# A change to a kernel

A Trainium2 kernel in raw Bass. Each change is traced through the code before it is run; then its result is given, and at the end why.

## The inputs

The reference program's inputs, by name, type and shape:

~~~text
x: float32 [6250, 512]
src: int32 [100000]
dst: int32 [100000]
node_vec1: float32 [6250, 1]
L0_gnn_W1: float32 [512, 8]
L0_gnn_b1: float32 [8]
L0_gnn_gamma: float32 [8]
L0_gnn_beta: float32 [8]
L0_gnn_W2: float32 [8, 512]
L0_gnn_b2: float32 [512]
L0_ffn_w_gate: float32 [1408, 512]
L0_ffn_w_up: float32 [1408, 512]
L0_ffn_w_down: float32 [512, 1408]
L1_gnn_alpha: float32 []
L1_gnn_W: float32 [512, 512]
L1_gnn_b: float32 [512]
L1_ffn_switch_w: float32 [16, 512]
L1_ffn_switch_b: float32 [16]
L1_ffn_expert_w: float32 [16, 512, 512]
L1_ffn_expert_b: float32 [16, 512]
~~~

## The kernel

This version passes the check below. Parts that the changes do not touch are left out, as marked.

~~~python
import concourse.bass as bass
from concourse import mybir
from contextlib import ExitStack
F32 = mybir.dt.float32
F32R = mybir.dt.float32r
BF16 = mybir.dt.bfloat16
F16 = mybir.dt.float16
I32 = mybir.dt.int32
I16 = mybir.dt.int16
U32 = mybir.dt.uint32
ALU = mybir.AluOpType
ACT = mybir.ActivationFunctionType
AX = mybir.AxisListType.X
ds = bass.ds
P = 128
N = 6250
D = 512
DK = D // P
NT = -(-N // P)
# ... lines 20 to 22 left out
EB = 7
EP = 112
C = EB * EP
U = 20
COLS = 4
V = 8
VS = 4
CU = -(-C // U)
CV = C // V
CX = C + U - 1
BY_U = -(-(1 << 16) // U)
assert all(n * BY_U >> 16 == n // U for n in range(C + 2 * U))
Q = 4
CQ = C // Q
FAR = NT * P
H = 8
H3 = 3 * H
HX = 32
F = 1408
FB = F // P
# ... lines 43 to 50 left out
class Steps:
    def __init__(self, eng, sem):
        self.eng, self.sem, self.n, self.i, self.per = eng, sem, 0, None, 0
    def body(self, i, per, first=0):
        self.i, self.per, self.start, self.k = i - first, per, self.n, 0
    def end(self, times):
        assert self.k == self.per, (self.k, self.per)
        self.n, self.i = self.start + times * self.per, None
    def step(self, ins):
        ins.then_inc(self.sem, 1)
        if self.i is None:
            self.n += 1
            self.eng.wait_ge(self.sem, self.n)
        else:
            self.k += 1
            self.eng.wait_ge(self.sem, self.i * self.per + (self.start + self.k))
def bc(ap, shape):
    return ap.to_broadcast(list(shape))
# ... lines 69 to 98 stand in the diff
def chunk_at(nc, first, b, k, size):
    at = nc.s_assert_within(first + b * U + k, 0, CX - size, skip_runtime_bounds_check_because=
                            "first + units * U <= CX, as block A computes the ranges")
    return ds(at, size)
def build_unit(nc, dve, t, ranges, dstT, tiota, onehot, msg, rest, mstage, split, ready, used, msg_ready):
    c0, units, rows, before = tile_range(dve, ranges, t, (0, 1, 2, 3))
    with dve.Fori(0, units) as b:
        dve.wait_ge(msg_ready, rows + b * (U // VS))
        dve.wait_ge(used, before + b + 1)
        at = chunk_at(nc, c0, b, 0, U)
        hi, mid, lo = (mstage[:, :, j * H:(j + 1) * H] for j in range(3))
        nc.vector.tensor_copy(hi, msg[:, at, :]).then_inc(split, 1)
        dve.wait_ge(split, (before + b) * 3 + 1)
        nc.vector.tensor_tensor(rest[:], msg[:, at, :], hi, ALU.subtract).then_inc(split, 1)
        dve.wait_ge(split, (before + b) * 3 + 2)
        nc.vector.tensor_copy(mid, rest[:]).then_inc(split, 1)
        dve.wait_ge(split, (before + b) * 3 + 3)
        nc.vector.tensor_tensor(lo, rest[:], mid, ALU.subtract)
        nc.vector.tensor_tensor(onehot[:], bc(tiota[:].unsqueeze(1), (P, U, P)),
                                bc(dstT[:, at].unsqueeze(2), (P, U, P)), ALU.is_equal).then_inc(ready, 1)
        dve.wait_ge(ready, before + b + 1)
def sum_rows(nc, pe, t, ranges, mstage, identb, zerob, acc, onehot, ready, used):
    units, before = tile_range(pe, ranges, t, (1, 3))
    nc.tensor.matmul(acc, identb[:], zerob[:, 0:H3], start=True, stop=False)
    with pe.Fori(0, units) as b:
        pe.wait_ge(ready, before + b + 1)
        for k in range(U):
            last = nc.tensor.matmul(acc, onehot[:, k, :], mstage[:, k, :], start=False, stop=False)
        last.then_inc(used, 1)
    return nc.tensor.matmul(acc, identb[:], zerob[:, 0:H3], start=False, stop=True)
def sum_columns(nc, pe, t, ranges, own, mstage, identb, zerob, acc, onehot, ready, used):
    units, before = tile_range(pe, ranges, t, (1, 3))
    for j in range(COLS):
        nc.tensor.matmul(acc[j * HX:(j + 1) * HX, :], own if j == 0 else zerob[:], identb[:], start=True, stop=False)
    with pe.Fori(0, units) as b:
        pe.wait_ge(ready, before + b + 1)
        for k in range(U):
            j = k % COLS
            last = nc.tensor.matmul(acc[j * HX:j * HX + H3, :], mstage[:, k, :], onehot[:, k, :], start=False, stop=False)
        last.then_inc(used, 1)
    for j in range(COLS):
        last = nc.tensor.matmul(acc[j * HX:(j + 1) * HX, :], zerob[:], identb[:], start=False, stop=True)
    return last
GROUPS = ((0, 1, 2, 3), (4, 5, 6))
def groups(loop, part):
# ... lines 144 to 166 left out
    def group(i, g, after, before):
        def beside(*place):
            if before is not None:
                run(behind.get(place, ()), *before)
            if after is not None:
                run(ahead.get(place, ()), *after)
# ... lines 173 to 181 left out
    for place in sorted(ahead):
        run(ahead[place], 0, 0)
# ... lines 184 to 192 left out
    for place in sorted(behind):
        run(behind[place], G - 1, 1)
# ... lines 195 to 205 left out
def program(nc, x, src, dst, node_vec, W1, b1, gamma, beta, W2, b2, w_gate, w_up, w_down,
            alpha, Wg, bg, switch_w, switch_b, expert_w, expert_b, out):
    with ExitStack() as whole:
        def sb(ctx, name, shape, dt):
            return ctx.enter_context(nc.sbuf_tensor(name, shape, dt))
        def pb(ctx, name, shape, dt):
            return ctx.enter_context(nc.psum_tensor(name, shape, dt))
        stage_sems = []
        def sem(name):
            stage_sems.append(nc.alloc_semaphore(name=name))
            return stage_sems[-1]
# ... lines 217 to 222 left out
        whole.enter_context(nc.allow_non_contiguous_dma(reason="small vectors and tables"))
        extremes = dram("extremes", (2, C), F32)
        units_row = dram("units_row", (1, 3, CQ), I32)
        lasts = dram("lasts", (1, NT), F32)
        expert_rows = dram("expert_rows", (SLOTS + P, D), F32)
        y_rows = dram("y_rows", (SLOTS, D), F32)
        z_rows = dram("z_rows", (NT * P, D), F32)
        hid1_rows = dram("hid1_rows", (NT * P, H), F32)
        hid2_rows = dram("hid2_rows", (NT * P, H), F32)
        x2_rows = dram("x2_rows", (NT * P, D), F32)
        xn2_rows = dram("xn2_rows", (NT * P, 2 * D), F16)
        wd_rows = dram("wd_rows", (FB, P, 2, D), F32)
# ... lines 235 to 249 stand in the diff
            "span var std degs degs_std fence span_ps spanr row_ps ranges pool hid1 stored ".split())}
        x_in = [sem(f"a_x_in{k}") for k in range(G)]
        with ExitStack() as ctx:
            src_em = sb(ctx, "src_em", [EP, EB * P], I32)
            dst_em = sb(ctx, "dst_em", [EP, EB * P], I32)
            src_f = sb(ctx, "src_f", [EP, EB * P], F32)
            dst_f = sb(ctx, "dst_f", [EP, EB * P], F32)
            hi_i = sb(ctx, "hi_i", [EP, EB * P], I32)
            hi_f = sb(ctx, "hi_f", [EP, EB, P], F32)
            lohi_i = sb(ctx, "lohi_i", [P, 3, C], I32)
            lo_f = sb(ctx, "lo_f", [P, C], F32)
            hiT_f = sb(ctx, "hiT_f", [P, C], F32)
# ... lines 262 to 267 left out
            rowi = sb(ctx, "rowi", [1, 3, NT], I32)
            w1 = sb(ctx, "w1", [P, DK, H], F32)
# ... lines 270 to 273 left out
            var = sb(ctx, "var", [P, G], F32)
# ... lines 275 to 280 left out
            h1 = sb(ctx, "h1", [P, NT, H], F32)
            HU = 14
            HG = C // (G * HU)
# ... lines 284 to 289 left out
            block = ctx.enter_context(nc.Block())
            @block.sync
            def _(sp):
# ... lines 293 to 302 left out
                with sp.Fori(1, G - 1) as i:
# ... lines 304 to 315 left out
                sp.dma_start(hid1_rows.rearrange("(t p) f -> p t f", p=P), hid[:]).then_inc(s["stored"], 16)
                sp.wait_ge(s["stored"], 16)
            @block.gpsimd
            def _(pool):
# ... lines 320 to 332 left out
                nc.gpsimd.memset(dstT[:, C:CX], FAR).then_inc(s["const"], 1)
            @block.vector
            def _(dve):
# ... lines 336 to 403 left out
                with dve.Fori(0, G) as i:
# ... lines 405 to 410 left out
                    dve.sem_inc(s["fence"], 1)
# ... lines 412 to 415 left out
                    nc.vector.tensor_copy(sig[:, 0:1], var[:, 0:1]).then_inc(s["var"], 1)
                    for m in range(2):
                        histogram(i, m)
                    dve.wait_ge(s["std"], i + 1)
# ... lines 420 to 437 left out
            def _(act):
# ... lines 439 to 443 left out
                with act.Fori(0, G) as i:
                    act.wait_ge(s["var"], i + 1)
                    nc.scalar.activation(rs[:, :, 0], var[:], ACT.Sqrt).then_inc(s["std"], 1)
# ... lines 447 to 457 left out
                    nc.scalar.copy(h1[:, ds(i * G, G), :].rearrange("p a b -> p (a b)"), pH[:, 0:G * H]).then_inc(s["h_used"], 1)
# ... lines 459 to 461 left out
            def _(pe):
# ... lines 463 to 484 left out
                def layer1(i, k):
# ... lines 486 to 488 left out
                    for c in range(DK):
                        last = nc.tensor.matmul(pH[:, k * H:(k + 1) * H], xT[:, k % 2, c * P:(c + 1) * P], w1[:, c, :],
# ... lines 491 to 498 left out
                with pe.Fori(0, G) as i:
# ... lines 500 to 505 left out
                        layer1(i, k)
                        if k % 2 == 0:
                            histogram(i, 2 + k // 2)
                    for m in range(2 + -(-G // 2), HG):
                        histogram(i, m)
                nc.tensor.matmul(pD[:, 0:NT], identb[:], zeros[:], start=False, stop=True).then_inc(s["hist"], 1)
        ffn = whole.enter_context(ExitStack())
        wgu = [sb(ffn, f"wgu_{n}", [P, 2 * FB, DK, P], F32R) for n in ("hi", "lo")]
        msg = sb(ffn, "msg", [P, CX, H], F32)
        onehot = sb(ffn, "onehot", [P, U, P], BF16)
# ... lines 516 to 530 stand in the diff
            wdraw = sb(ctx, "wdraw", [P, FB, P], F32)
            wdq = sb(ctx, "wdq", [P, 2, FB, P], F32)
            wdT = sb(ctx, "wdT", [P, 2, FB, P], F32R)
            sc = sb(ctx, "sc", [P, 3, FB], F32)
            vec = sb(ctx, "vec", [P, 3, H], F32)
            agg = sb(ctx, "agg", [P, NT, H], F32)
            sq = sb(ctx, "sq", [P, NT, H], F32)
            mean = sb(ctx, "mean", [P, NT], F32)
            var = sb(ctx, "bvar", [P, NT], F32)
            rstd = sb(ctx, "rstd", [P, NT], F32)
            nw = sb(ctx, "bnw", [P, NT], F32)
            rest = sb(ctx, "rest", [P, 2, NT * H], F32)
            sig = sb(ctx, "bsig", [P, 1], F32)
            zeros = sb(ctx, "zeros", [P, D], F32)
            units = sb(ctx, "units", [1, 3, CQ], I32)
            ext = sb(ctx, "ext", [1, 2, C], F32)
            ur = sb(ctx, "ur", [1, 5, CQ], F32)
            tr = sb(ctx, "tr", [1, 6, NT], F32)
            ti = sb(ctx, "ti", [1, 2, NT], I32)
# ... lines 550 to 552 left out
            block = ctx.enter_context(nc.Block())
            @block.sync
            def _(sp):
                sp.wait_ge(s["zero"], 1)
                with sp.Fori(0, (SLOTS + P) // P) as i:
                    sp.dma_start(expert_rows[ds(i * P, P), :], zeros[:]).then_inc(s["zeroed"], 16)
                rest_rows = (SLOTS + P) % P
                sp.dma_start(expert_rows[SLOTS + P - rest_rows:SLOTS + P, :], zeros[0:rest_rows, :]).then_inc(s["zeroed"], 16)
                sp.dma_start(ext[0:1, :, :], extremes.rearrange("(a m) c -> a m c", a=1)).then_inc(s["ext_in"], 16)
                sp.dma_start(tr[0:1, 0, :], lasts).then_inc(s["ext_in"], 16)
                for j, v in enumerate((b1, gamma, beta)):
                    sp.dma_start(vec[:, j, :], v.partition_broadcast(P)).then_inc(s["small_in"], 16)
                with sp.Fori(0, FB) as i:
                    for j, w in enumerate((w_gate, w_up)):
                        wait_alone(sp, s["wq"], i * 2 + (j + 1), s["fence_sp"])
                        sp.dma_start(wraw[:, j, :, :].rearrange("p a b -> p (a b)"), w[ds(i * P, P), :]).then_inc(w_in[j], 16)
                with sp.Fori(0, DK) as i:
                    wait_alone(sp, s["d_wq"], i + 1, s["fence_sp"])
                    sp.dma_start(wdraw[:].rearrange("p a b -> p (a b)"), w_down[ds(i * P, P), :]).then_inc(wd_in, 16)
                    wait_alone(sp, s["d_lo"], (i + 1) * 3 + 1, s["fence_sp"])
                    for j in range(2):
                        sp.dma_start(wd_rows[:, :, j, ds(i * P, P)].rearrange("b f o -> f b o"),
                                     wdT[:, j, :, :].bitcast(F32)).then_inc(s["d_out"], 16)
                    wait_alone(sp, s["d_out"], (i + 1) * 32, s["fence_sp"])
                sp.wait_ge(s["tables"], 1)
                sp.dma_start(units_row, units[:]).then_inc(s["tables_out"], 16)
                sp.wait_ge(s["tables_out"], 16)
                sp.wait_ge(s["zeroed"], ((SLOTS + P) // P + 1) * 16)
                sp.wait_ge(s["hid2"], 1)
                sp.dma_start(hid2_rows.rearrange("(t p) f -> p t f", p=P), hid[:]).then_inc(s["stored"], 16)
# ... lines 583 to 590 stand in the diff
                own = Steps(dve, s["dve"])
                own.step(nc.vector.memset(zeros[:], 0.0))
                dve.sem_inc(s["zero"], 1)
                dve.sem_inc(s["wq"], 2)
                dve.sem_inc(s["d_wq"], 1)
                def quantize(w, q, n):
                    full = (P, n, P)
                    scale, over, under = (sc[:, j, 0:n] for j in range(3))
                    own.step(nc.vector.tensor_reduce(scale, w, AX, ALU.add, apply_absolute_value=True))
                    own.step(nc.vector.tensor_scalar(scale, scale, 1.0 / P, EPS, ALU.mult, ALU.add))
# ... lines 601 to 606 left out
                with dve.Fori(0, FB) as i:
                    own.body(i, 14)
                    for j in range(2):
                        dve.wait_ge(w_in[j], (i + 1) * 16)
                        quantize(wraw[:, j], [wq[:, j, 0], wq[:, j, 1]], DK).then_inc(s["wq"], 1)
                        dve.wait_ge(s["wq"], i * 2 + (j + 3))
                    for j in range(2):
                        dve.wait_ge(s["hi"], i * 2 + (j + 1))
                        at = wgu[1][:, ds(i + j * FB, 1)].rearrange("p a b c -> p (a b) c")
                        hi = wgu[0][:, ds(i + j * FB, 1)].rearrange("p a b c -> p (a b) c").bitcast(F32)
                        nc.vector.tensor_tensor(at, pW[j][:], hi, ALU.subtract).then_inc(s["lo_done"], 1)
                own.end(FB)
                with dve.Fori(0, DK) as i:
                    own.body(i, 7)
                    dve.wait_ge(wd_in, (i + 1) * 16)
                    quantize(wdraw[:], [wdq[:, 0], wdq[:, 1]], FB).then_inc(s["d_wq"], 1)
                    dve.wait_ge(s["d_wq"], i + 2)
                    for m in range(3):
                        g = slice(4 * m, min(4 * m + 4, FB))
                        dve.wait_ge(s["d_hi"], i * 3 + (m + 1))
                        nc.vector.tensor_tensor(wdT[:, 1, g, :], pW[m % 2][:, 0:g.stop - g.start, :],
                                                wdT[:, 0, g, :].bitcast(F32), ALU.subtract).then_inc(s["d_lo"], 1)
                own.end(DK)
                dve.wait_ge(s["ext_in"], 32)
# ... lines 631 to 642 left out
                dve.sem_inc(s["tables"], 1)
                own.step(nc.vector.tensor_copy(tiota[:], iota[:]))
                with dve.Fori(0, NT) as t:
                    own.body(t, 1)
                    build_unit(nc, dve, t, ranges, dstT, tiota, onehot, msg, mrest, mstage, s["split"], s["onehot"], s["used"], s["msg"])
                    dve.wait_ge(s["agg"], t + 1)
                    own.step(nc.vector.tensor_scalar_add(tiota[:], tiota[:], float(P)))
                    nc.vector.tensor_reduce(agg[:, ds(t, 1), :].rearrange("p a b -> p (a b)"),
                                            acc.rearrange("p (a f) -> p f a", f=H), AX, ALU.add).then_inc(s["agg_used"], 1)
                own.end(NT)
                dve.wait_ge(s["agg_used"], NT + 1)
                dve.wait_ge(s["small_in"], 48)
                full = (P, NT, H)
# ... lines 656 to 659 left out
                tt(agg[:], agg[:], hid[:], ALU.add)
                tt(agg[:], agg[:], per_node(dinv), ALU.mult)
                tt(agg[:], agg[:], b1_, ALU.add)
                own.step(nc.vector.tensor_reduce(mean[:], agg[:], AX, ALU.add))
                own.step(nc.vector.tensor_scalar_mul(mean[:], mean[:], 1.0 / H))
                tt(agg[:], agg[:], per_node(mean), ALU.subtract)
                tt(sq[:], agg[:], agg[:], ALU.mult)
                own.step(nc.vector.tensor_reduce(var[:], sq[:], AX, ALU.add))
                own.step(nc.vector.tensor_scalar(var[:], var[:], 1.0 / H, EPS, ALU.mult, ALU.add))
                nc.vector.memset(sig[:], 0.0).then_inc(s["var"], 1)
                dve.wait_ge(s["std"], 1)
                newton(nc, own, rstd[:], var[:], nw[:])
                tt(agg[:], agg[:], per_node(rstd), ALU.mult)
                tt(agg[:], agg[:], gamma_, ALU.mult)
                tt(agg[:], agg[:], beta_, ALU.add)
                own.step(nc.vector.tensor_scalar_max(agg[:], agg[:], 0.0))
                tt(hid[:], agg[:], per_node(dinv), ALU.mult)
                dve.sem_inc(s["hid2"], 1)
                own.step(nc.vector.memset(own3[:], 0.0))
                split3(nc, own, own3, hid, rest)
                for j in range(3):
                    own.step(nc.vector.tensor_copy(own3[:, :, H3 + j], degroot[:]))
                    if j < 2:
                        own.step(nc.vector.tensor_tensor(degroot[:], degroot[:], own3[:, :, H3 + j], ALU.subtract))
            @block.scalar
            def _(act):
                with act.Fori(0, FB) as i:
                    for j in range(2):
                        act.wait_ge(s["ps"], i * 2 + (j + 1))
                        nc.scalar.copy(wgu[0][:, ds(i + j * FB, 1)].rearrange("p a b c -> p (a b) c"), pW[j][:]).then_inc(s["hi"], 1)
                with act.Fori(0, DK) as i:
                    act.wait_ge(s["d_wq"], i + 2)
                    for m in range(3):
                        g = slice(4 * m, min(4 * m + 4, FB))
                        act.wait_ge(s["d_ps"], i * 3 + (m + 1))
                        nc.scalar.copy(wdT[:, 0, g, :], pW[m % 2][:, 0:g.stop - g.start, :]).then_inc(s["d_hi"], 1)
                act.wait_ge(s["var"], 1)
                nc.scalar.activation(rstd[:], var[:], ACT.Sqrt).then_inc(s["std"], 1)
            @block.tensor
            def _(pe):
                pe.sem_inc(s["used"], 1)
                pe.sem_inc(s["agg_used"], 1)
                pe.sem_inc(s["lo_done"], 2)
                with pe.Fori(0, FB) as i:
                    for j in range(2):
                        pe.wait_ge(s["wq"], i * 2 + (j + 3))
                        pe.wait_ge(s["lo_done"], i * 2 + (j + 1))
                        for k in range(DK):
                            last = nc.tensor.transpose(pW[j][:, k, :], wq[:, j, 0, k, :], ident[:])
                        last.then_inc(s["ps"], 1)
                pe.wait_ge(s["lo_done"], 2 * FB + 2)
                pe.sem_inc(s["d_lo"], 1)
                with pe.Fori(0, DK) as i:
                    pe.wait_ge(s["d_wq"], i + 2)
                    for m in range(3):
                        pe.wait_ge(s["d_lo"], i * 3 + (1 if m < 2 else 2))
                        for k in range(4 * m, min(4 * m + 4, FB)):
                            last = nc.tensor.transpose(pW[m % 2][:, k - 4 * m, :], wdq[:, 0, k, :], ident[:])
                        last.then_inc(s["d_ps"], 1)
                with pe.Fori(0, NT) as t:
                    pe.wait_ge(s["agg_used"], t + 1)
                    sum_rows(nc, pe, t, ranges, mstage, identb, zerob, acc, onehot,
# ... lines 722 to 731 stand in the diff
        wd_in = [sem(f"c_wd_in{j}") for j in range(2)]
        with ExitStack() as ctx:
            xr = sb(ctx, "xr", [P, G, D], F32)
            xn = sb(ctx, "xn", [P, 2, D], F32)
            xT = [sb(ctx, f"xT{g}", [P, 2, DK, len(ks) * P], F32R) for g, ks in enumerate(GROUPS)]
            hT = sb(ctx, "hT", [P, 2, 2, 4 * P], F32R)
            sil = sb(ctx, "sil", [P, 4 * P], F32)
            wd = sb(ctx, "wd", [P, 2, 2, D], F32R)
            w2b = sb(ctx, "w2b", [P, D], F32)
            own_rows = sb(ctx, "own_rows", [P, 4, HX], BF16)
# ... lines 742 to 754 left out
            aggT = sb(ctx, "aggT", [P, 4, P], F32)
            st = part("statistics", 4, 6)
            mv = part("mean and variance", 2, 4, 2)
            var = part("variance", 2, 4)
# ... lines 759 to 762 left out
            pA = pb(ctx, "pAc", [P, 512], F32)
            pB = pb(ctx, "pB", [P, DK, P], F32)
            pB_flat = pB[:].rearrange("p a b -> p (a b)")
            acc = pA[:, 0:P]
            block = ctx.enter_context(nc.Block())
            SMALL_IN = (3 * COLS + 3 + 2) * 16
            def before_tile(eng, name, i, k, n):
                if not isinstance(i, int) or i * G + k >= n:
                    eng.wait_ge(s[name], i * G + (k - n + 1))
            def steps_before(i, g, f):
# ... lines 773 to 779 stand in the diff
                def load_x(i, k):
                    last = isinstance(i, int) and i * G + k == NT - 1
                    rows = LAST if last else P
                    sp.dma_start(xr[0:rows, k, :], x[ds((i * G + k) * P, rows), :]).then_inc(x_in[k], 16)
                full = (NT - 1) * P
                sp.wait_ge(s["nv_clear"], 1)
                for j in range(COLS):
                    for m in range(3):
                        at = j * HX + m * H
                        sp.dma_start(w2b[at:at + H, :], W2).then_inc(s["small_in"], 16)
                for m in range(3):
                    sp.dma_start(w2b[H3 + m:H3 + m + 1, :], b2.rearrange("(a n) -> a n", a=1)).then_inc(s["small_in"], 16)
                sp.dma_start(nv[:, 0:NT - 1], node_vec[0:full, :].rearrange("(t p) a -> p (t a)", p=P)).then_inc(s["small_in"], 16)
                sp.dma_start(nv[0:LAST, NT - 1:NT], node_vec[full:N, :]).then_inc(s["small_in"], 16)
                for k in range(G):
                    load_x(0, k)
                def gate(i, g, f):
                    step, slot = steps_before(i, g, f), (g * FB + f) % 2
                    wait_alone(sp, s["down"], step + 1, s["fence_sp"])
                    sp.dma_start(wd[:, slot, :, :].bitcast(F32), wd_rows[f]).then_inc(wd_in[slot], 16)
                def rows(i, k, j):
                    T = i * G + k
                    wait_alone(sp, s["x2"], T + 2, s["fence_sp"])
                    sp.dma_start(x2_rows[ds(T * P, P), :], xr[:, k, :]).then_inc(x2_out[k], 16)
                    wait_alone(sp, s["row_lo"], T + 2, s["fence_sp"])
                    sp.dma_start(xn2_rows[ds(T * P, P), :], pair[:].rearrange("p a b -> p (a b)")).then_inc(row_out, 16)
                    wait_alone(sp, row_out, T * 16 + 16, s["fence_sp"])
                    sp.sem_inc(s["row_stored"], 1)
                    if not isinstance(i, int) or i < G - 1:
                        wait_alone(sp, x2_out[k], (i + 1) * 16, s["fence_sp"])
                        load_x(i + 1, k)
                groups(sp.Fori, Part(gate=gate, rows=rows))
# ... lines 812 to 814 left out
            def _(pe):
                for n in ("used", "silu", "hmul", "xT_lo"):
                    pe.sem_inc(s[n], 1)
                pe.sem_inc(s["down"], 2)
                pe.wait_ge(s["small_in"], SMALL_IN)
                def sums(i, k, j):
                    T = i * G + k
                    wait_alone(pe, s["own_rows"], T + 1, s["fence_pe"])
                    if not (isinstance(i, int) and i == 0 and k == 0):
                        wait_alone(pe, s["aggT"], T, s["fence_pe"])
                    sum_columns(nc, pe, T, ranges, own_rows[:, j, :], mstage, identb, zerob, acc, onehot,
                                s["onehot"], s["used"]).then_inc(s["agg"], 1)
                def layer1(i, k, j):
                    T = i * G + k
                    wait_alone(pe, s["relu"] if j else s["xT_lo"], T if j else T + 1, s["fence_pe"])
                    wait_alone(pe, s["aggT"], T + 1, s["fence_pe"])
                    nc.tensor.matmul(pB_flat, aggT[:, j, :], w2b[:], start=True, stop=True).then_inc(s["conv"], 1)
                def turn(i, k, j):
                    T = i * G + k
                    wait_alone(pe, s["xn"], T + 1, s["fence_pe"])
                    wait_alone(pe, s["xT_lo"], T + 1, s["fence_pe"])
# ... lines 836 to 838 left out
                def hidden(ps, i, g, f, which):
                    hi, lo = (w[:, which * FB + f] for w in wgu)
                    x_hi, x_lo = xT[g][:, 0], xT[g][:, 1]
                    n = len(GROUPS[g]) * P
                    terms = [(w, v, c) for c in range(DK) for w, v in ((hi, x_hi), (hi, x_lo), (lo, x_hi))]
# ... lines 844 to 846 left out
                def gate(i, g, f):
                    if f == 0:
                        wait_alone(pe, s["xT_lo"], i * G + (GROUPS[g][-1] + 2), s["fence_pe"])
                    wait_alone(pe, s["silu"], steps_before(i, g, f) + 1, s["fence_pe"])
                    hidden(pG, i, g, f, 0).then_inc(s["gate_ps"], 1)
                def up(i, g, f):
                    wait_alone(pe, s["hmul"], steps_before(i, g, f) + 1, s["fence_pe"])
                    hidden(pU, i, g, f, 1).then_inc(s["up_ps"], 1)
                def down(i, g, f):
                    step = steps_before(i, g, f)
                    slot = (g * FB + f) % 2
                    if f == 0:
                        wait_alone(pe, s["x2"], i * G + GROUPS[g][0] + 1, s["fence_pe"])
                    wait_alone(pe, wd_in[slot], (i * FB + ((g * FB + f) // 2 + 1)) * 16, s["fence_pe"])
                    wait_alone(pe, s["h_lo"], step + 2, s["fence_pe"])
# ... lines 862 to 869 left out
            def _(act):
# ... lines 871 to 874 left out
                def sums(i, k, j):
                    T = i * G + k
                    act.wait_ge(s["agg"], T + 1)
                    before_tile(act, "conv", i, k, 3)
                    nc.scalar.copy(aggT[:, j, :], acc).then_inc(s["aggT"], 1)
                def layer1(i, k, j):
                    T = i * G + k
                    act.wait_ge(s["conv"], T + 1)
# ... lines 883 to 886 left out
                    nc.scalar.activation(xn[:, j % 2, :], pB_flat, ACT.Relu, scale=dinv[:, ds(T, 1)]).then_inc(s["relu"], 1)
                def scale(i, g):
                    n = len(GROUPS[g])
                    act.wait_ge(s["var"], i * 2 + (g + 1))
                    nc.scalar.activation(rs[:, 0, 0:n, 0], var[:, 0, 0:n], ACT.Sqrt).then_inc(s["std"], 1)
# ... lines 892 to 912 left out
                def scale_rows(i, g):
                    n = len(GROUPS[g])
                    act.wait_ge(s["var2"], i * 2 + (g + 1))
                    nc.scalar.activation(rs[:, 1, 0:n, 0], var[:, 1, 0:n], ACT.Sqrt).then_inc(s["std2"], 1)
# ... lines 917 to 928 left out
            def _(dve):
# ... lines 930 to 932 left out
                nc.vector.memset(nv[:], 0.0).then_inc(s["nv_clear"], 1)
                def build(i, k, j):
                    T = i * G + k
                    before_tile(dve, "agg", i, k, 3)
                    nc.vector.tensor_copy(own_rows[:, j, :], own3[:, ds(T, 1), :].rearrange("p a b -> p (a b)")).then_inc(s["own_rows"], 1)
                    build_unit(nc, dve, T, ranges, dstT, tiota, onehot, msg, mrest, mstage, s["split"], s["onehot"], s["used"], s["msg"])
                    own.step(nc.vector.tensor_scalar_add(tiota[:], tiota[:], float(P)))
                def layer1(i, k, j):
                    T = i * G + k
                    if isinstance(i, int) and i == 0:
                        dve.wait_ge(s["small_in"], SMALL_IN)
                    dve.wait_ge(s["relu"], T + 1)
# ... lines 945 to 947 left out
                def stats_of(g, m, ready):
# ... lines 949 to 952 left out
                    dve.sem_inc(s["fence_dve"], 1)
# ... lines 954 to 956 left out
                    own.step(nc.vector.tensor_scalar_add(var[:, m, 0:len(ks)], mv[:, m, 0:len(ks), 1], EPS))
                    dve.sem_inc(ready, 1)
                def scales_of(g, m, done):
                    n = len(GROUPS[g])
                    newton(nc, own, rs[:, m, 0:n, 0], var[:, m, 0:n], spare4[:, 0:n])
# ... lines 962 to 964 left out
                def stats(i, g):
                    dve.wait_ge(s["x1"], i * G + (GROUPS[g][-1] + 1))
                    dve.wait_ge(s["xT_lo"], i * G + (GROUPS[g][0] + 1))
                    stats_of(g, 0, s["var"])
                def scale(i, g):
                    dve.wait_ge(s["std"], i * 2 + (g + 1))
# ... lines 971 to 990 left out
                    stats_of(g, 1, s["var2"])
                def scale_rows(i, g):
                    dve.wait_ge(s["std2"], i * 2 + (g + 1))
                    scales_of(g, 1, s["rs2"])
                def rows(i, k, j):
                    T = i * G + k
                    dve.wait_ge(s["row_hi"], T + 1)
                    nc.vector.tensor_tensor(pair[:, 1, :], xn[:, j % 2, :], pair[:, 0, :], ALU.subtract).then_inc(s["row_lo"], 1)
                groups(dve.Fori, Part(build=build, layer1=layer1, stats=stats, scale=scale, turn=turn, up=up,
                                      residual=residual, scale_rows=scale_rows, rows=rows,
# ... lines 1001 to 1006 stand in the diff
            "const wT_ps wT scaled aT_ps aT conv x3 var std rs xf xT_ps xT logits lg_done lg expd onehot cum placed "
            "z normed scatter scattered stores stored dve pool".split())}
        landed = [[sem(f"d_landed{h}_{k}") for k in range(Q)] for h in range(4)]
        route = whole.enter_context(ExitStack())
        gidx = sb(route, "gidx", [P, NT], I32)
        pkeep = sb(route, "pkeep", [P, NT], F32)
        with ExitStack() as ctx:
            agg = sb(ctx, "agg3", [P, NT + 1, D], F32)
            rows = sb(ctx, "rows", [P, 4, Q, 2 * D], F16)
            units = sb(ctx, "units3", [1, 3, CQ], I32)
            idx = sb(ctx, "idx3", [P, 4, Q], I32)
# ... lines 1018 to 1020 left out
            dstF = sb(ctx, "dstF", [P, C], F32)
# ... lines 1022 to 1041 left out
            var = sb(ctx, "dvar", [P, G], F32)
# ... lines 1043 to 1054 left out
            sidx = sb(ctx, "sidx", [P, G], I32)
# ... lines 1056 to 1063 left out
            block = ctx.enter_context(nc.Block())
# ... lines 1065 to 1072 left out
            def third(loop, tile, early, late, enter, leave):
# ... lines 1074 to 1076 left out
                def body(i):
                    fixed = isinstance(i, int)
                    for k in range(G):
                        place = 0
# ... lines 1081 to 1102 left out
            def plan(**step):
                def table(places):
# ... lines 1105 to 1129 left out
            def _(pool):
# ... lines 1131 to 1138 left out
                def issue(u, h):
                    wait_alone(pool, s["rows_used"], u + 1, s["fence"])
                    nc.gpsimd.tensor_copy(idx[:, h, :], srcT[:, ds(u * Q, Q)]).then_inc(s["idx"], 1)
                    wait_alone(pool, s["idx"], u + 1, s["fence"])
                    for k in range(Q):
                        nc.gpsimd.indirect_dma_start(
                            rows[:, h, k, :], None, xn2_rows,
                            bass.IndirectOffsetOnAxis(ap=idx[:, h, k:k + 1], axis=0)).then_inc(landed[h][k], 16)
                def drain(h, times):
                    for k in range(Q):
                        pool.wait_ge(landed[h][k], times * 16)
# ... lines 1150 to 1160 left out
                def finish(i, k):
                    T = i * G + k
                    wait_alone(pool, s["normed"], T + 1, s["fence"])
# ... lines 1164 to 1168 left out
            def _(sp):
                sp.dma_start(units[:], units_row).then_inc(s["tables_in"], 16)
                sp.dma_start(wg[:], Wg.rearrange("(m p) d -> p m d", p=P)).then_inc(s["w_in"], 16)
                sp.dma_start(bgb[:], bg.partition_broadcast(P)).then_inc(s["small_in"], 16)
                sp.dma_start(alp[:], alpha.partition_broadcast(P)).then_inc(s["small_in"], 16)
                sp.dma_start(sw[:], switch_w).then_inc(s["small_in"], 16)
                sp.dma_start(swb[:], switch_b.partition_broadcast(P)).then_inc(s["small_in"], 16)
                def load(i, k):
                    T = i * G + k
                    wait_alone(sp, s["x3"], T + 1, s["fence_sp"])
# ... lines 1179 to 1181 left out
                def finish(i, k):
                    T = i * G + k
                    wait_alone(sp, s["z"], T + 1, s["fence_sp"])
                    sp.dma_start(z_rows[ds(T * P, P), :], zb[:, k % 2, :]).then_inc(s["stores"], 16)
                    wait_alone(sp, s["stores"], T * 16 + 16, s["stored"])
                third(sp.Fori, ((1, load), (0, None), (0, None)), *plan(finish=finish), lambda i: None, lambda: None)
            @block.tensor
            def _(pe):
# ... lines 1190 to 1196 left out
                pe.wait_ge(s["small_in"], 64)
# ... lines 1198 to 1213 left out
                with pe.Fori(0, CQ // 4) as i:
                    for h in range(4):
# ... lines 1216 to 1218 left out
                        wait_alone(pe, s["rows_ready"], u + 1, s["fence_pe"])
                        with pe.Fori(0, tiles) as k:
                            wait_alone(pe, s["oh_ready"], visits + k + 1, s["fence_pe"])
                            wait_alone(pe, s["added"], value(pe, free), s["fence_pe"])
                            visit(h)
                            pe.reg_mov(free, visits + k + 3)
                def turn_sums(i, k):
                    T = i * G + k
                    wait_alone(pe, s["scaled"], T + 1, s["fence_pe"])
                    wait_alone(pe, s["aT"], T + before(k), s["fence_pe"])
# ... lines 1229 to 1231 left out
                def convolve(i, k):
                    T = i * G + k
                    wait_alone(pe, s["aT"], T + (1 + FREE), s["fence_pe"])
                    wait_alone(pe, s["x3"], T + before(k), s["fence_pe"])
                    for c in range(DK):
                        last = nc.tensor.matmul(pW[k % 2][:], aT[:, k % 2, c, :], wgT[:, c, :], start=(c == 0), stop=(c == DK - 1))
                    last.then_inc(s["conv"], 1)
                def turn(i, k):
                    T = i * G + k
                    wait_alone(pe, s["xf"], T + 1, s["fence_pe"])
                    wait_alone(pe, s["xT"], T + before(k), s["fence_pe"])
# ... lines 1243 to 1245 left out
                def logits(i, k):
                    T = i * G + k
                    wait_alone(pe, s["xT"], T + (1 + FREE), s["fence_pe"])
                    if k == 0:
                        wait_alone(pe, s["lg"], i + 1, s["fence_pe"])
# ... lines 1251 to 1254 left out
                def cumulate(i, _):
                    wait_alone(pe, s["onehot"], i + 1, s["fence_pe"])
# ... lines 1257 to 1263 left out
            def _(act):
# ... lines 1265 to 1271 left out
                def sums_out(i, k):
                    T = i * G + k
                    act.wait_ge(s["aT_ps"], T + (1 + FREE))
                    act.wait_ge(s["conv"], T + before(k))
                    nc.scalar.copy(aT[:, k % 2], pT[k % 2][:]).then_inc(s["aT"], 1)
                def stats(i, _):
                    act.wait_ge(s["var"], i + 1)
                    nc.scalar.activation(rs[:, 0, :], var[:], ACT.Sqrt).then_inc(s["std"], 1)
# ... lines 1280 to 1294 left out
                def finish(i, k):
                    T = i * G + k
                    act.wait_ge(s["placed"], i + 1)
                    wait_alone(act, s["stored"], T + before(k), s["fence_act"])
# ... lines 1299 to 1306 left out
            def _(dve):
# ... lines 1308 to 1311 left out
                dve.sem_inc(s["stored"], FREE)
# ... lines 1313 to 1317 left out
                dve.wait_ge(s["small_in"], 64)
# ... lines 1319 to 1328 left out
                def add_pending(v):
                    wait_alone(dve, s["mm_done"], v + 2, s["fence_dve"])
                    wait_alone(dve, s["added"], v + 2, s["fence_dve"])
# ... lines 1332 to 1334 left out
                with dve.Fori(0, CQ // 4) as i:
                    for h in range(4):
# ... lines 1337 to 1339 left out
                        with dve.Fori(0, tiles) as k:
                            tile = within(first + k, NT - 1)
                            wait_alone(dve, s["mm_done"], value(dve, made), s["fence_dve"])
# ... lines 1343 to 1352 left out
                wait_alone(dve, s["added"], visits + tiles + 2, s["fence_dve"])
                def scale(i, k):
                    T = i * G + k
                    wait_alone(dve, s["aT_ps"], T + before(k), s["fence_dve"])
                    nc.vector.tensor_scalar(scaled[:, k % 2, :], agg_at(T), invdeg[:, ds(T, 1)], None,
                                            ALU.mult).then_inc(s["scaled"], 1)
                def residual(i, k):
                    T = i * G + k
                    wait_alone(dve, s["loaded"], T + 1, s["fence_dve"])
# ... lines 1362 to 1365 left out
                    wait_alone(dve, s["conv"], T + (1 + FREE), s["fence_dve"])
# ... lines 1367 to 1369 left out
                def stats(i, _):
                    dve.sem_inc(s["fence_dve"], 1)
# ... lines 1372 to 1375 left out
                    dve.sem_inc(s["var"], 1)
                def scales(i, _):
                    wait_alone(dve, s["std"], i + 1, s["fence_dve"])
# ... lines 1379 to 1383 left out
                def routes(i, _):
                    wait_alone(dve, s["logits"], i * G + (G + FREE), s["fence_dve"])
# ... lines 1386 to 1395 left out
                    dve.sem_inc(s["onehot"], 1)
                def place(i, _):
                    c = [col[:, j, :] for j in range(8)]
                    at = ds(i * G, G)
                    wait_alone(dve, s["cum"], i + 1, s["fence_dve"])
                    wait_alone(dve, s["scattered"], i * G + FREE, s["fence_dve"])
                    for k in range(G):
                        own.step(nc.vector.tensor_tensor(base[:, k + 1, :], pC[:, (G + k) * NX:(G + k + 1) * NX], base[:, k, :], ALU.add))
                    own.step(nc.vector.tensor_tensor(w16[:], pC[:, 0:G * NX].rearrange("p (a b) -> p a b", b=NX), base[:, 0:G, :], ALU.add))
                    nc.vector.tensor_copy(base[:, 0, :], base[:, G, :])
                    own.step(nc.vector.tensor_tensor(w16[:], w16[:], oh16[:], ALU.mult))
                    own.step(nc.vector.tensor_reduce(c[0], w16[:], AX, ALU.add))
                    own.step(nc.vector.tensor_scalar(c[1], c[0], float(CAP), None, ALU.is_le))
                    own.step(nc.vector.scalar_tensor_tensor(c[2], rt[:], float(CAP), c[0], ALU.mult, ALU.add))
                    own.step(nc.vector.tensor_scalar_add(c[2], c[2], -1.0))
                    nc.vector.tensor_tensor(gidx[:, at], c[2], c[1], ALU.mult)
                    own.step(nc.vector.tensor_scalar(c[3], c[2], trash[:], None, ALU.subtract))
                    own.step(nc.vector.tensor_tensor(c[3], c[3], c[1], ALU.mult))
                    nc.vector.tensor_scalar(sidx[:], c[3], trash[:], None, ALU.add)
                    wait_alone(dve, s["expd"], i + 1, s["fence_dve"])
                    own.step(nc.vector.tensor_reduce(c[4], ex[:], AX, ALU.add))
                    own.step(nc.vector.reciprocal(c[4], c[4]))
                    own.step(nc.vector.tensor_mul(c[5], c[4], c[1]))
                    nc.vector.tensor_copy(pkeep[:, at], c[5])
                    own.step(nc.vector.tensor_sub(c[6], c[4], c[5]))
                    own.step(nc.vector.tensor_mul(c[7], c[6], rs[:, 0, :]))
                    nc.vector.tensor_copy(fin[:, 0:2, :], rs[:])
                    nc.vector.tensor_scalar_add(fin[:, 2, :], c[7], 1.0)
                    own.step(nc.vector.tensor_mul(fin[:, 3, :], c[6], rs[:, 1, :]))
                    dve.sem_inc(s["placed"], 1)
# ... lines 1426 to 1429 left out
        s = {n: sem("e_" + n) for n in (
            "y_free y_stored wT_ps wT xT_ps xT y y_ps fence_sp fence_pe fence_dve".split())}
        w_in = [sem(f"e_w_in{j}") for j in range(2)]
        b_in = [sem(f"e_b_in{j}") for j in range(2)]
        r_in = [sem(f"e_r_in{j}") for j in range(ET)]
        y_out = [sem(f"e_y_out{j}") for j in range(ET)]
        with ExitStack() as ctx:
# ... lines 1437 to 1448 left out
            def _(sp):
# ... lines 1450 to 1459 left out
                with sp.Fori(0, NX // 2) as i:
                    for j in range(2):
                        e = i * 2 + j
                        for m, n in enumerate(sizes):
                            wait_alone(sp, s["xT_ps"], e * ET + (ET + m + 1), s["fence_sp"])
                            load_rows((e + 1) % NX, m)
                            wait_alone(sp, s["y"], e * ET + (m + 3), s["fence_sp"])
# ... lines 1467 to 1478 left out
            def _(pe):
# ... lines 1480 to 1483 left out
                with pe.Fori(0, NX // 2) as i:
                    for j in range(2):
                        e = i * 2 + j
                        wait_alone(pe, w_in[j], (i + 1) * 16, s["fence_pe"])
                        for c in range(DK):
                            wait_alone(pe, s["wT"], e * DK + (c + 1), s["fence_pe"])
# ... lines 1490 to 1492 left out
                        def product(m):
                            n = sizes[m]
                            wait_alone(pe, s["xT"], e * ET + (m + 3), s["fence_pe"])
                            if m == 0:
                                wait_alone(pe, s["wT"], e * DK + (DK + 2), s["fence_pe"])
                            wait_alone(pe, s["y"], e * ET + (m + 1), s["fence_pe"])
# ... lines 1499 to 1502 left out
                        for m, n in enumerate(sizes):
                            wait_alone(pe, r_in[m], (e + 1) * 16, s["fence_pe"])
                            wait_alone(pe, s["xT"], e * ET + (m + 1), s["fence_pe"])
# ... lines 1506 to 1512 left out
            def _(act):
# ... lines 1514 to 1527 left out
            def _(dve):
                with dve.Fori(0, NX // 2) as i:
                    for j in range(2):
                        e = i * 2 + j
                        wait_alone(dve, b_in[j], (i + 1) * 16, s["fence_dve"])
                        for m, n in enumerate(sizes):
                            wait_alone(dve, s["y_ps"], e * ET + (m + 1), s["fence_dve"])
                            dve.sem_inc(s["y_free"], 1)
                            wait_alone(dve, s["y_stored"], e * ET + (m + 1), s["fence_dve"])
                            nc.vector.tensor_tensor(ye[0:n, m, :], pY[m % 2][0:n, :], be[0:n, j, :], ALU.add).then_inc(s["y"], 1)
        next_stage()
        s = {n: sem("f_" + n) for n in "idx fence fence_sp fence_dve done out_free".split()}
        y_in, z_in, o_out = ([sem(f"f_{n}{k}") for k in range(G)] for n in ("y_in", "z_in", "o_out"))
        with ExitStack() as ctx:
            idx = sb(ctx, "idx4", [P, G], I32)
# ... lines 1543 to 1547 left out
            def _(pool):
                with pool.Fori(0, G) as i:
                    wait_alone(pool, s["done"], i * G + 1, s["fence"])
                    nc.gpsimd.tensor_copy(idx[:], gidx[:, ds(i * G, G)]).then_inc(s["idx"], 1)
                    wait_alone(pool, s["idx"], i + 1, s["fence"])
                    for k in range(G):
                        nc.gpsimd.indirect_dma_start(yl[:, k, :], None, y_rows,
                                                     bass.IndirectOffsetOnAxis(ap=idx[:, k:k + 1], axis=0)).then_inc(y_in[k], 16)
            @block.sync
            def _(sp):
                def load(i, k):
                    sp.dma_start(zl[:, k, :], z_rows[ds((i * G + k) * P, P), :]).then_inc(z_in[k], 16)
                def store(i, k, rows=P):
                    wait_alone(sp, s["done"], i * G + (k + 2), s["fence_sp"])
# ... lines 1562 to 1575 left out
            def _(dve):
                dve.sem_inc(s["done"], 1)
                dve.sem_inc(s["out_free"], G)
                with dve.Fori(0, G) as i:
                    for k in range(G):
                        T = i * G + k
                        wait_alone(dve, y_in[k], (i + 1) * 16, s["fence_dve"])
                        wait_alone(dve, z_in[k], (i + 1) * 16, s["fence_dve"])
                        wait_alone(dve, s["out_free"], T + 1, s["fence_dve"])
# ... lines 1585 to 1628 left out
~~~

## The check

Each version is built for the chip and then run in the instruction-level simulator with its race detector on. The run must end, and the outputs must be finite and agree with the reference within bounds. A version can fail by a data race, a semaphore race, a deadlock, NaN or inf, wrong values, a read of memory that it has not written, or a refusal by the build. The simulator fills memory that was never written with NaN and refuses most reads of bytes that still belong to an earlier tile. The race detector takes semaphore waits and drains, with what follows from them, as order. Queue order serves between TensorE's matmuls and transposes, except in the row-tile case below; on another engine it does not order a compute instruction's write after an earlier compute instruction's read, whatever the distance. It also counts as data races, when nothing orders them, two engines on one PSUM bank and 32-partition quadrant, reads included; two matmuls from different row tiles of one tiling mode into one bank and quadrant; and two Pool instructions in which different Q7 cores both read or both write the same 16 partitions, the cores being counted from each operand's start partition. A wait on an engine's compute instruction covers its earlier compute instructions. Most reads of SBUF or PSUM bytes last written under another tensor's name are refused, padding included.

## Change 1, to the kernel above

~~~diff
--- before.py
+++ after.py
@@ -69,30 +69,17 @@
 def wait_alone(eng, sem, value, fence):
     eng.wait_ge(sem, value)
     eng.sem_inc(fence, 1)
-def gather_units(nc, pool, table, srcT, idx, stage, msg, landed, idx_ready, msg_ready, fence):
-    def issue(u, h):
-        nc.gpsimd.tensor_copy(idx[:, h, :], srcT[:, ds(u * V, V)]).then_inc(idx_ready, 1)
-        pool.wait_ge(idx_ready, u + 1)
-        pool.sem_inc(fence, 1)
-        for k in range(V):
-            nc.gpsimd.indirect_dma_start(
-                stage[:, h, k, :], None, table,
-                bass.IndirectOffsetOnAxis(ap=idx[:, h, k:k + 1], axis=0)).then_inc(landed[h][k], 16)
-    def place(u, h, times):
-        for k in range(V):
-            pool.wait_ge(landed[h][k], times * 16)
-        pool.sem_inc(fence, 1)
-        nc.gpsimd.tensor_copy(msg[:, ds(u * V, V), :], stage[:, h, :, :]).then_inc(msg_ready, V // VS)
-        pool.wait_ge(msg_ready, (u + 1) * (V // VS))
-    issue(0, 0)
-    with pool.Fori(0, CV // 2 - 1) as i:
-        issue(i * 2 + 1, 1)
-        place(i * 2, 0, i + 1)
-        issue(i * 2 + 2, 0)
-        place(i * 2 + 1, 1, i + 1)
-    issue(CV - 1, 1)
-    place(CV - 2, 0, CV // 2)
-    place(CV - 1, 1, CV // 2)
+def gather_units(nc, pool, table, srcT, msg, landed, msg_ready):
+    def arrived(u):
+        pool.wait_ge(landed[u % 2], (u // 2 + 1) * V * 16)
+        pool.sem_inc(msg_ready, V // VS)
+    for u in range(CV):
+        for c in range(u * V, (u + 1) * V):
+            nc.gpsimd.indirect_dma_start(msg[:, c, :], None, table,
+                                         bass.IndirectOffsetOnAxis(ap=srcT[:, c:c + 1], axis=0)).then_inc(landed[u % 2], 16)
+        if u > 0:
+            arrived(u - 1)
+    arrived(CV - 1)
 def tile_range(eng, ranges, t, rows):
     top = {0: (0, C - 1), 1: (1, CU + 1), 2: (1, C // VS + U // VS), 3: (0, NT * (CU + 1))}
     return [eng.value_load(ranges[0:1, j, ds(t, 1)], min_val=top[j][0], max_val=top[j][1]) for j in rows]
@@ -235,15 +222,16 @@
         ident = sb(whole, "ident", [P, P], F32)
         identb = sb(whole, "identb", [P, P], BF16)
         iota = sb(whole, "iota", [P, P], F32)
-        srcT = sb(whole, "srcT", [P, C], I16)
+        srcT = sb(whole, "srcT", [P, C], I32)
         dstT = sb(whole, "dstT", [P, CX], I16)
         ranges = sb(whole, "ranges", [1, 4, NT], I32)
         dinv = sb(whole, "dinv", [P, NT], F32)
         invdeg = sb(whole, "invdeg", [P, NT], F32)
-        hid = sb(whole, "hid", [P, NT, H], F32)
-        own3 = sb(whole, "own3", [P, NT, HX], BF16)
-        degroot = sb(whole, "degroot", [P, NT], F32)
         zerob = sb(whole, "zerob", [P, HX], BF16)
+        convs = whole.enter_context(ExitStack())
+        hid = sb(convs, "hid", [P, NT, H], F32)
+        own3 = sb(convs, "own3", [P, NT, HX], BF16)
+        degroot = sb(convs, "degroot", [P, NT], F32)
         s = {n: sem("a_" + n) for n in (
             "ext_out const cleared src_in dst_in w1_in stats xn xT_ps xT h_ps h_used "
             "dve lists_f lists_ps lists_used lo_hi ol oh hist_used hist "
@@ -516,15 +504,13 @@
         mstage = sb(ffn, "mstage", [P, U, H3], BF16)
         mrest = sb(ffn, "mrest", [P, U, H], F32)
         tiota = sb(ffn, "tiota", [P, P], F32)
-        idx = sb(ffn, "idx", [P, 2, V], I32)
-        stage = sb(ffn, "stage", [P, 2, V, H], F32)
         next_stage()
         s = {n: sem("b_" + n) for n in (
-            "tables tables_out zero zeroed ext_in fence fence_sp small_in wq ps hi lo_done dve idx msg onehot used agg agg_used var std hid2 stored "
-            "split d_wq d_ps d_hi d_lo d_out".split())}
+            "tables tables_out zero zeroed ext_in fence fence_sp small_in wq ps hi lo_done dve msg onehot used agg agg_used var std hid2 stored "
+            "tail split d_wq d_ps d_hi d_lo d_out".split())}
         w_in = [sem(f"b_w_in{j}") for j in range(2)]
         wd_in = sem("b_wd_in")
-        landed = [[sem(f"b_landed{h}_{k}") for k in range(V)] for h in range(2)]
+        landed = [sem(f"b_landed{h}") for h in range(2)]
         with ExitStack() as ctx:
             wraw = sb(ctx, "wraw", [P, 2, DK, P], F32)
             wq = sb(ctx, "wq", [P, 2, 2, DK, P], F32)
@@ -583,8 +569,9 @@
                 sp.wait_ge(s["stored"], 16)
             @block.gpsimd
             def _(pool):
-                nc.gpsimd.memset(msg[:, C:CX, :], 0.0)
-                gather_units(nc, pool, hid1_rows, srcT, idx, stage, msg, landed, s["idx"], s["msg"], s["fence"])
+                nc.gpsimd.memset(msg[:, C:CX, :], 0.0).then_inc(s["tail"], 1)
+                pool.wait_ge(s["tail"], 1)
+                gather_units(nc, pool, hid1_rows, srcT, msg, landed, s["msg"])
                 pool.sem_inc(s["msg"], U // VS)
             @block.vector
             def _(dve):
@@ -722,10 +709,10 @@
                              s["onehot"], s["used"]).then_inc(s["agg"], 1)
         next_stage()
         s = {n: sem("c_" + n) for n in (
-            "small_in nv_clear idx msg fence fence_sp fence_pe fence_dve onehot used split agg own_rows aggT conv relu "
+            "small_in nv_clear msg fence fence_sp fence_pe fence_dve onehot used split agg own_rows aggT conv relu "
             "x1 var std rs xn xT_ps xT_hi xT_lo gate_ps up_ps silu hmul h_hi h_lo down x2 var2 std2 rs2 "
             "xn2 row_hi row_lo row_stored dve".split())}
-        landed = [[sem(f"c_landed{h}_{k}") for k in range(V)] for h in range(2)]
+        landed = [sem(f"c_landed{h}") for h in range(2)]
         x_in = [sem(f"c_x_in{k}") for k in range(G)]
         x2_out = [sem(f"c_x2_out{k}") for k in range(G)]
         row_out = sem("c_row_out")
@@ -773,7 +760,7 @@
                 return i * (2 * FB) + (g * FB + f)
             @block.gpsimd
             def _(pool):
-                gather_units(nc, pool, hid2_rows, srcT, idx, stage, msg, landed, s["idx"], s["msg"], s["fence"])
+                gather_units(nc, pool, hid2_rows, srcT, msg, landed, s["msg"])
                 pool.sem_inc(s["msg"], U // VS)
             @block.sync
             def _(sp):
@@ -1001,6 +988,7 @@
                                       enter=lambda i: own.body(i, 2 * (3 + 6) * 2 + G, 1),
                                       leave=lambda: own.end(G - 2)))
         ffn.close()
+        convs.close()
         next_stage()
         s = {n: sem("d_" + n) for n in (
             "tables_in w_in small_in idx fence fence_sp fence_pe fence_dve fence_act rows_ready rows_used oh_ready mm_done added loaded loads "
~~~

### Trace

1. The hunks, in order.
   - `gather_units`: the Pool copy of indices into `idx`, the staging buffer `stage` and the Pool copy into `msg` are gone. Each column's indirect DMA writes `msg[:, c, :]`, with offsets `srcT[:, c:c+1]`. `landed` becomes two semaphores, and the loop is unrolled.
   - Whole-kernel buffers: `srcT` goes I16 to I32. `zerob` is allocated earlier. `hid`, `own3` and `degroot` move into `convs`.
   - Stage b buffers: `idx` and `stage` go, semaphore `idx` goes, `tail` comes, `landed` is flattened.
   - Stage b Pool: the memset of `msg[:, C:CX, :]` increments `tail`, and Pool waits for it.
   - Stage c: semaphores alike, and the new call.
   - After stage c: `convs.close()` follows `ffn.close()`.

2. Constants: C = 7*112 = 784, V = 8, CV = 98, VS = 4, U = 20, CX = 803. The loop covers u = 0..97 and c = 0..783, so every column is gathered once.

3. Semaphore counts. At u=0, columns 0..7 are issued on `landed[0]`, 8*16 = 128 in all. At u=1, columns 8..15 are issued on `landed[1]`, then `arrived(0)` waits `landed[0] >= 128`. At u=2, columns 16..23 go on `landed[0]`, then `arrived(1)` waits `landed[1] >= 128`. At u=50, `arrived(49)` waits `landed[1] >= 25*128 = 3200`. Last, u=97 issues, `arrived(96)` waits `landed[0] >= 49*128 = 6272`, and `arrived(97)` waits the same on `landed[1]`.

4. Can a wait be met by another unit's increments? The Trainium skill's DMA page warns that two in-flight DMAs on one semaphore can fill each other's count. Here eight share it, but the wait asks for the sum of all eight. Unit u+2, the next user of that semaphore, is issued only after `arrived(u)` in iteration u+1. When the wait for 128 on `landed[0]` runs, only columns 0..7 have ever incremented it. At u=50 the 25 odd units 1..49 are the only ones issued on `landed[1]`, giving exactly 3200. No partial mix can meet the value.

5. Does `msg_ready` still say what DVE needs? DVE waits `rows + b * (U // VS)`. Formerly the copy into `msg` added V//VS = 2; now `pool.sem_inc(msg_ready, V // VS)` adds 2 after the full landing wait. Sum: 98*2 + 5 = 201, which equals the bound C//VS + U//VS = 196 + 5. Pool executes wait then increment, so an increment is never earlier than its data. Unit order is kept, since `arrived(u-1)` runs in ascending u. DVE's read of `msg[:, at, :]` therefore follows the DMAs of those columns.

6. Is the tail memset still ordered before DVE reads columns 784..802? The old chain was a later Pool copy whose completion covered the memset. That is gone, and a bare `sem_inc` would not wait for the engine. `.then_inc(s["tail"], 1)` with `pool.wait_ge(s["tail"], 1)` precedes every `msg` increment. The bytes are disjoint from those of the DMAs. In stage c there is no memset, but `msg` is the same tensor in `ffn` and its tail stays written.

7. Removed waits: `idx_ready` protected the DMA's offset read of a Pool-written `idx`. The offsets now come from `srcT`, made in stage a and only read afterwards. The waits on `landed` before the copy become the waits before the increment. Reuse of `stage` needed the wait on `msg_ready`; with no reuse inside one gather, none is needed, as each column of `msg` has one writer.

8. Is `msg` overwritten in stage c while stage b still reads it? DVE's `build_unit` of stage b lies inside the earlier `nc.Block()`, and stage c's DMAs are issued in a later one, after `next_stage()`. The body of `next_stage` is not printed; every semaphore set is renewed across it. Data dependence goes through it already: `hid2_rows` is stored in b (SP waits `stored >= 16`) and gathered in c. Pool itself leaves each gather only after 6272 on both semaphores, so no DMA outlives its block.

9. Operands. Offset `srcT[:, c:c+1]` is [128,1] I32, as `idx[:, h, k:k+1]` was. The destination is [128, 8] F32, 32 contiguous bytes per partition, on `nc.gpsimd`, where the Trainium skill places indirect DMAs. An I16 offset would have been a wrong width; the dtype change covers that. Dim 0 alone steps partitions. In flight there are at most 16 DMAs, as before (`issue(1)` before `place(0)`).

10. `srcT` writers are in left-out lines of stage a, so the converting instruction cannot be read. Later use: stage d `nc.gpsimd.tensor_copy(idx[:, h, :], srcT[:, ds(u * Q, Q)])` becomes I32 to I32, plain. Values are node rows and fit either type.

11. Names. `idx` in d is `idx3`, in f `idx4`; `landed` is redefined in d. No printed line of b or c uses `s["idx"]`, `stage` or the old `idx`. `s["fence"]` remains listed, merely unused there.

12. Lifetimes. `convs` opens before `ffn` and closes after it, so frees nest. `zerob` is outside. Printed stage d to f lines use `dinv`, `invdeg`, `srcT`, `gidx`, and none names `hid`, `own3` or `degroot`. New tensors over those bytes must be written under their own names, as those over the freed `ffn` bytes must.

13. Space, per partition. `srcT` +1568, `idx` -64, `stage` -512: +992 in b and c. From d on: +1568 - (1568+3136+196) = -3332. Stage c printed: whole 512+256+512+3136+1606+784+196+196+64+1568+3136+196 = 12162; `ffn` 90112+25696+5120+960+640+512 = 123040; stage buffers 14336+4096+28672+8192+2048+8192+2048+256+2048 = 69888. The sum is 205090, against about 212992 usable. Left-out lines add `pair` (about 2 KiB from its use) and small statistics, so the total cannot be formed. About 5.8 KB remains for those small ones; nothing printed overruns.

14. Weighing: the riskiest new access is the DMA write straight into `msg` that DVE reads. It is closed by `pool.wait_ge(landed[u % 2], (u // 2 + 1) * V * 16)` before the increment. The leftover risks are space in stage c and unseen uses of freed tensors or of `srcT` as I16. No printed line leads to a failure, so a pass is expected.

Verdict before the run: it passes the check (chance of passing: 82 in 100).

### Result

The version passed the check. It also gave the right result on a Trainium2 chip.

## Why change 1 passed

A near version failed with a data race:

~~~text
RaceCondition: Single-core race (core 0)
READ(msg) without proper synchronization with prior op WRITE(msg) which is Pool instruction #15, but this READ is only synchronized with Pool instructions through #14.
Prior Instruction I-1031 :  PL Memset out=[dt.float32@msg_set+6272:[[6424, 128], [1, 152]]] mode=Const constant=0 
Current Instruction I-3889 : DVE TensorCopy out=[dt.bfloat16@mstage_set:[[480, 128], [24, 20], [1, 8]]] in=[dt.float32@msg_set:R[DVE_tmp_3898][[6424, 128], [1, 160]]]  update:S[b_split]++1
~~~

From that version to this one:

~~~diff
--- before.py
+++ after.py
@@ -508,5 +508,5 @@
         s = {n: sem("b_" + n) for n in (
             "tables tables_out zero zeroed ext_in fence fence_sp small_in wq ps hi lo_done dve msg onehot used agg agg_used var std hid2 stored "
-            "split d_wq d_ps d_hi d_lo d_out".split())}
+            "tail split d_wq d_ps d_hi d_lo d_out".split())}
         w_in = [sem(f"b_w_in{j}") for j in range(2)]
         wd_in = sem("b_wd_in")
@@ -570,5 +570,6 @@
             @block.gpsimd
             def _(pool):
-                nc.gpsimd.memset(msg[:, C:CX, :], 0.0)
+                nc.gpsimd.memset(msg[:, C:CX, :], 0.0).then_inc(s["tail"], 1)
+                pool.wait_ge(s["tail"], 1)
                 gather_units(nc, pool, hid1_rows, srcT, msg, landed, s["msg"])
                 pool.sem_inc(s["msg"], U // VS)
~~~

The easiest place to break is the tail of `msg`, columns 784 to 802. The old Pool copy into `msg` carried `.then_inc(msg_ready, V // VS)`, so a DVE wait on it also covered the earlier memset. The change replaces that copy with a bare `pool.sem_inc(msg_ready, V // VS)`. The PSUM page of the Trainium skill states that a sequencer increment may fire while earlier engine work is in flight, and that the increment belongs on the producing instruction. The waits on `landed` cover the DMAs only.

So `nc.gpsimd.memset(msg[:, C:CX, :], 0.0).then_inc(s["tail"], 1)` followed by `pool.wait_ge(s["tail"], 1)` keeps the order: every `msg` increment then comes after the zeros.

The near version lacks exactly those two parts and the name `tail`. Its message names the pair: the Pool Memset I-1031, whose offset 6272 is 784*8 and count 152 is 19*8, against the DVE TensorCopy I-3889 reading 20*8 = 160 elements of `msg`, ordered only through Pool #14 while the memset is #15.

The DMA columns hold because each wait asks for the full sum of its units, and unit u+2 is issued only after `arrived(u)`.

The trace in hindsight. The forecast was right. Step 6 decided it, naming the lost cover of the Pool copy and the `tail` wait; steps 3 to 5 soundly closed the semaphore counts (128, 3200 and 6272 on `landed`, 201 on `msg`).

Step 12 is false in "Printed stage d to f lines use `dinv`": the printed uses of `dinv` are in stages b and c (`per_node(dinv)`, `scale=dinv[:, ds(T, 1)]`); stage d prints `invdeg`. `dinv` lies outside `convs`, so the conclusion stands.

Steps 8, 10, 12 and 13 rested partly on left-out lines: `next_stage`, the writer of `srcT`, other uses of the freed tensors, and the small stage c tensors. The pass settles those for the check, the space doubt included; the chip gave the right result too.

To carry over, when a Pool copy that carried a semaphore increment is replaced by DMAs and a bare `sem_inc`, list the earlier Pool writes its completion covered, and check that each is still covered before the consumer is released: by a wait on its own increment or on that of a later Pool compute instruction, or by a drain.
